# A change to a kernel

A Trainium2 kernel in raw Bass for eight cores. Each change is traced through the code before it is run; then its result is given, and at the end why.

## The inputs

From the reference program:

~~~python
kernel_name = 'mk_prb_d1_jaxref_2048_5bef3d'
def setup_inputs(seed: int = 0):
    np.random.seed(seed)
    _w = jnp.asarray
    def _L0_attn_setup():
        import jax, jax.numpy as jnp
        import numpy as np
        B, S, D = (2, 2048, 2048)
        H, NOPE, ROPE, VD, LORA = (16, 128, 64, 128, 512)
        GS, BASE = (128, 10000.0)
        def _fp4_fakequant(w):
            wt = w.T
            K, N = wt.shape
            g = wt.reshape(K // GS, GS, N)
            amax = jnp.clip(jnp.max(jnp.abs(g), axis=1, keepdims=True), 1e-08, None)
            ws = jnp.clip(g / amax * 6.0, -6.0, 6.0)
            q = jnp.round(ws * 2.0)
            deq = q / 2.0 * (amax / 6.0)
            return deq.reshape(K, N)
        def _apply_rope(x, cos, sin):
            xe, xo = (x[..., ::2], x[..., 1::2])
            re = xe * cos - xo * sin
            ro = xo * cos + xe * sin
            return jnp.stack([re, ro], axis=-1).reshape(x.shape)
        key = jax.random.key(seed)
        ks = jax.random.split(key, 6)
        std = 0.02
        x = jax.random.normal(ks[0], (B, S, D), dtype=jnp.float32)
        wq = _fp4_fakequant(jax.random.normal(ks[1], (H * (NOPE + ROPE), D), dtype=jnp.float32) * std)
        wkv_a = _fp4_fakequant(jax.random.normal(ks[2], (LORA + ROPE, D), dtype=jnp.float32) * std)
        wkv_b = _fp4_fakequant(jax.random.normal(ks[3], (H * (NOPE + VD), LORA), dtype=jnp.float32) * std)
        wo = _fp4_fakequant(jax.random.normal(ks[4], (D, H * VD), dtype=jnp.float32) * std)
        return {'x': x, 'wq': wq, 'wkv_a': wkv_a, 'wkv_b': wkv_b, 'wo': wo}
    _L0_attn_in = _L0_attn_setup()
    def _L0_ffn_setup():
        import jax, jax.numpy as jnp
        import numpy as np
        B, T, D, F, E, K = (2, 1024, 2048, 768, 16, 2)
        key = jax.random.key(seed)
        k0, k1, k2, k3, k4 = jax.random.split(key, 5)
        scale = 0.02
        return {'x': jax.random.normal(k0, (B, T, D), dtype=jnp.float32), 'router_w': jax.random.normal(k1, (D, E), dtype=jnp.float32) * scale, 'gate_w': jax.random.normal(k2, (E, D, F), dtype=jnp.float32) * scale, 'up_w': jax.random.normal(k3, (E, D, F), dtype=jnp.float32) * scale, 'down_w': jax.random.normal(k4, (E, F, D), dtype=jnp.float32) * scale}
    _L0_ffn_in = _L0_ffn_setup()
    _d = {
        "L0_attn_x": _L0_attn_in["x"],
        "L0_attn_wq": _L0_attn_in["wq"],
        "L0_attn_wkv_a": _L0_attn_in["wkv_a"],
        "L0_attn_wkv_b": _L0_attn_in["wkv_b"],
        "L0_attn_wo": _L0_attn_in["wo"],
        "L0_ffn_router_w": _L0_ffn_in["router_w"],
        "L0_ffn_gate_w": _L0_ffn_in["gate_w"],
        "L0_ffn_up_w": _L0_ffn_in["up_w"],
        "L0_ffn_down_w": _L0_ffn_in["down_w"],
    }
    _x0 = _d["L0_attn_x"]
    _d["L0_attn_x"] = jax.random.normal(jax.random.fold_in(jax.random.key(seed), 1), (8, 2048, 2048), dtype=_x0.dtype)
    del _x0
    return _d
~~~

## The kernel

This version passes the check below. Parts that the changes do not touch are left out, as marked.

~~~python
import numpy as np
from contextlib import ExitStack
import concourse.bass as bass
import concourse.mybir as mybir
from concourse.bass_utils import run_bass_kernel_spmd
F32 = mybir.dt.float32
BF16 = mybir.dt.bfloat16
I32 = mybir.dt.int32
AF = mybir.ActivationFunctionType
ALU = mybir.AluOpType
AX = mybir.AxisListType
S = 2048
D = 2048
H = 16
# ... lines 15 to 21 left out
ND = 16
NFC = 6
SCALE = float(1.0 / np.sqrt(NOPE + ROPE))
MAGIC = 12582912.0
TWO_PI = 6.283185307179586
CW1 = 6.28125
# ... lines 28 to 37 stand in the diff
NW = 6
NGU = 3
NDR = 3
# ... lines 41 to 45 left out
def slot_n(s):
    return CBIG if s < NBIG else 128
def row_tiles(s):
    return [(0, 128), (128, 128), (256, CBIG - 256)] if s < NBIG else [(0, 128)]
def slot_row(s):
    return s * CBIG if s < NBIG else SROW0 + (s - NBIG) * 128
TAIL_AT, TAIL_N = 256, CBIG - 256
def slot_tiles(s, dc):
    if s >= NBIG:
        return [0]
    return [0, 128, TAIL_AT] if dc % 2 else [0, 128]
def n_aux(u):
    return {"K": 1, "V": 1, "G": 2, "X": 2}[u[0]] if u[0] != "D" else len(slot_tiles(u[1], u[2]))
STEPS = [(h, g, i) for h in range(H) for g in range(4) for i in range(4)]
def kv_units(st):
# ... lines 61 to 63 left out
    if h + 1 < H and k >= 8 and k % 2 == 0:
        out.append(("K", h + 1, (k - 8) // 2))
    if h % 2 == 1 and h + 1 < H and k < 8:
        out.append(("V", (h + 1) // 2, k))
    return out
def unit_cost(u):
    big = u[1] < NBIG
    if u[0] == "G":
        return 4.5 if big else 2.0
    if u[0] == "X":
# ... lines 74 to 82 left out
    moe = [("X", SEQ[0], tl) for tl in range(len(row_tiles(SEQ[0])))]
# ... lines 84 to 110 left out
AUX = {}
# ... lines 112 to 118 left out
XU = [u for u in ORDER if u[0] == "X"]
# ... lines 120 to 144 left out
def pair_no(G, k):
    h, g = divmod(G, 4)
# ... lines 147 to 159 stand in the diff
def schedule():
    streams = {
        "S": [("S", h, g, i, c) for h, g, i in STEPS for c in range(g + 1)],
        "T": [("T", G, k) for G in range(4 * H) for k in range(pairs(G))],
        "O": [("O", G, k) for G in range(4 * H) for k in range(pairs(G))],
# ... lines 165 to 168 left out
    free = {"PE": 0.0, "ACT": 0.0, "DVE": 0.0}
    order = {"PE": [], "ACT": [], "DVE": []}
    waiting = {"ACT": [], "DVE": []}
    moves = []
    loads = [0.0]
    work = {"S": 0.0, "U": 0.0}
    def pe_work(x):
        if x[0] == "S":
# ... lines 177 to 186 left out
    def weights_at(what, big, span):
        t = max(loads[0], free["PE"] + 1.2) + (span if big else 0.3)
# ... lines 189 to 232 left out
                o = last_aux(("X", u[1], len(row_tiles(u[1])) - 1))
# ... lines 234 to 239 left out
    def then(x):
        if x[0] == "S":
# ... lines 242 to 259 left out
        elif x[0] == "O":
            if x == last_pair(x[1]):
                waiting["ACT"].append((("oS", x[1]), ("oS", x[1]), 0.6, [x]))
        else:
            _, u, b = x
            a, big = AUX[u] + b, u[0] in "KV" or u[1] < NBIG
            if u[0] == "X":
                m = row_tiles(u[1])[u[2]][1] / 128
                waiting["ACT" if b else "DVE"].append((("E", a), ("E", u, b), (1.0 if b else 0.68) * m + 0.02, [x]))
                if b and X_NO[u] + NXR < len(XU):
# ... lines 270 to 276 stand in the diff
                else:
                    waiting["DVE"].append((("E", a), ("E", u, 1), w, [x, ("E", a - 1)]))
                    if G_NO[u] + NGU < len(GU):
                        weights_at(("gu", G_NO[u] + NGU), GU[G_NO[u] + NGU][1] < NBIG, 8.5)
            else:
                waiting["ACT"].append((("E", a), ("E", u, b), 0.6, [x]))
                if u[0] == "D" and b == n_aux(u) - 1:
                    j = D_NO[u]
                    for f in ([j] if u[1] >= NBIG else [] if u[2] % 2 == 0 else [j - 1, j]):
                        if f + NDR < len(DU):
                            weights_at(("dd", f + NDR), DU[f + NDR][1] < NBIG, 6.5)
# ... lines 288 to 291 left out
    while any(at[k] < len(streams[k]) for k in streams) or waiting["ACT"] or waiting["DVE"]:
        best = None
        for e in ("ACT", "DVE"):
            kinds = set()
            for op in waiting[e]:
                r = ready(op[3]) if op[1][0] not in kinds else None
                kinds.add(op[1][0])
                if r is not None:
                    start = max(r, free[e])
# ... lines 301 to 303 left out
        for k in streams:
            if at[k] < len(streams[k]):
                r = ready(needs(streams[k][at[k]]))
                if r is not None:
                    heads[k] = max(r, free["PE"])
        if heads and (best is None or min(heads.values()) < best[0]):
            now = min(heads.values())
            able = [k for k in heads if heads[k] <= now + 0.05]
            scores, units = work["S"] / total["S"], work["U"] / total["U"]
            if "S" in able and scores <= units:
                k = "S"
# ... lines 315 to 318 left out
            elif "U" in able and (units <= scores + 0.004 or "S" not in able):
                k = "U"
            else:
                k = "S"
# ... lines 323 to 326 left out
            free["PE"] = now + pe_work(x)
            end[x] = free["PE"]
            order["PE"].append(x)
# ... lines 330 to 335 stand in the diff
            free[e] = start + op[2]
            end[op[0]] = free[e]
# ... lines 338 to 345 stand in the diff
PE_ORDER, ACT_ORDER, DVE_ORDER, SP_ORDER, SPAN = schedule()
def build_nc():
    nc = bass.Bass("TRN2", target_bir_lowering=False)
    x = nc.dram_tensor("x", [S, D], F32, kind="ExternalInput").ap()
    wq = nc.dram_tensor("wq", [24, 128, 2048], F32, kind="ExternalInput").ap()
# ... lines 351 to 357 left out
    out = nc.dram_tensor("out", [S, D], F32, kind="ExternalOutput").ap()
    xn_d = nc.dram_tensor("xn_d", [S, D], BF16).ap()
    xs_d = nc.dram_tensor("xs_d", [ROWS, D], BF16).ap()
    ys_d = nc.dram_tensor("ys_d", [ROWS, D], BF16).ap()
    qn_d = nc.dram_tensor("qn_d", [H, 128, S], BF16).ap()
    qr_d = nc.dram_tensor("qr_d", [H // 2, 128, S], BF16).ap()
    o_d = nc.dram_tensor("o_d", [4, 128, H * 512], BF16).ap()
    with ExitStack() as Gs:
        EG = Gs.enter_context
        def sem(name):
            return EG(nc.semaphore(name))
        def sems(name, n):
            return [EG(nc.semaphore(f"{name}{k}")) for k in range(n)]
        s_inv, s_id, s_pc, s_tidx, s_zt = sem("inv"), sem("ident"), sem("pconst"), sem("tidx"), sem("zt")
        s_xt, s_xst, s_xr = sems("xt", 3), sems("xst", 4), sems("xr", 2)
        s_zero, s_sc = sem("zero"), sems("sc", 2)
        s_w, s_rwl = sems("w", NW), sem("rwl")
        s_var, s_rstd, s_xn, s_tp, s_xte = sem("var"), sem("rstd"), sem("xn"), sem("tp"), sem("xte")
        s_rt, s_q, s_qe, s_sw, s_rot = sem("rt"), sem("q"), sem("qe"), sem("sw"), sem("rot")
        s_args, s_tab, s_M, s_rk, s_e2, s_pos = (sem("args"), sem("tab"), sem("M"), sem("rk"),
                                                 sem("e2"), sem("pos"))
        s_rows = sem("rows")
        s_dlt, s_qst, s_qrst = sem("dlt"), sems("qst", 2), sem("qrst")
        s_endA, s_endB, s_stored = sem("endA"), sem("endB"), sem("stored")
        s_S, s_max, s_exp, s_dif, s_d, s_norm = (sem("S"), sem("max"), sem("exp"), sem("dif"),
                                                 sem("d"), sem("norm"))
        s_T, s_Te, s_av, s_oe = sem("T"), sem("Te"), sem("av"), sem("oe")
# ... lines 385 to 391 stand in the diff
        s_W, s_fin, s_base, s_tile = sem("W"), sem("fin"), sem("base"), sem("tile")
        cT = EG(nc.sbuf_tensor("cT", [128, 4 * 2048], BF16))
        kr = EG(nc.sbuf_tensor("kr", [128, 2048], BF16))
        guring = [EG(nc.sbuf_tensor(f"guring{k}", [128, 4096], BF16)) for k in range(NGU)]
        xT = [EG(nc.sbuf_tensor(f"xT{k}", [128, ND * CBIG], BF16)) for k in range(2)]
# ... lines 397 to 399 left out
        kT0 = EG(nc.sbuf_tensor("kT0", [128, 2048], BF16))
        qn0 = EG(nc.sbuf_tensor("qn0", [128, 2048], BF16))
        vS0 = EG(nc.sbuf_tensor("vS0", [128, NT * 256], BF16))
        oT0 = [kT0[:, h * 512:(h + 1) * 512] for h in range(4)] + [qn0[:, h * 512:(h + 1) * 512] for h in range(4)] \
# ... lines 404 to 413 left out
        with ExitStack() as As:
            EA = As.enter_context
# ... lines 416 to 422 stand in the diff
            qst = [vS0[:, 0:2048], ddring[2][:, 0:2048]]
            qrst = vS0[:, 2048:4096]
            qA = [EA(nc.sbuf_tensor(f"qA{k}", [128, 512], BF16)) for k in range(2)]
            rt1 = EA(nc.sbuf_tensor("rt1", [128, 512], F32))
            rt2 = EA(nc.sbuf_tensor("rt2", [128, 512], F32))
            inv = EA(nc.sbuf_tensor("inv", [128, 2], F32))
            eps = EA(nc.sbuf_tensor("eps", [128, 1], F32))
            stat = EA(nc.sbuf_tensor("stat", [128, 24], F32))
            mv = [EA(nc.sbuf_tensor(f"mv{k}", [128, 2], F32)) for k in range(3)]
            rs = [EA(nc.sbuf_tensor(f"rs{k}", [128, 1], F32)) for k in range(3)]
            swapM = EA(nc.sbuf_tensor("swapM", [128, 128], BF16))
            strictU = EA(nc.sbuf_tensor("strictU", [128, 128], BF16))
            onesM = EA(nc.sbuf_tensor("onesM", [128, 128], BF16))
# ... lines 436 to 442 stand in the diff
            lg = EA(nc.sbuf_tensor("lg", [128, 256], F32))
            oh1 = EA(nc.sbuf_tensor("oh1", [128, 256], F32))
            oh2 = EA(nc.sbuf_tensor("oh2", [128, 256], F32))
            tA = EA(nc.sbuf_tensor("tA", [128, 256], F32))
            tB = EA(nc.sbuf_tensor("tB", [128, 256], F32))
            tC = EA(nc.sbuf_tensor("tC", [128, 256], F32))
            Mb = EA(nc.sbuf_tensor("Mb", [128, 256], BF16))
            tot = EA(nc.sbuf_tensor("tot", [128, 256], F32))
            inc = EA(nc.sbuf_tensor("inc", [128, 256], F32))
            rank = lg
            v16 = [EA(nc.sbuf_tensor(f"v16_{k}", [128, 16], F32)) for k in range(24)]
            m1, m2, kk, dlt, e2 = v16[0], v16[1], v16[2], v16[3], v16[4]
            psT = [EA(nc.psum_tensor(f"psTA{k}", [128, 1024], BF16)) for k in range(2)]
            psR = EA(nc.psum_tensor("psR", [128, 512], F32))
            psQ = [EA(nc.psum_tensor(f"psQ{k}", [128, 512], F32)) for k in range(4)]
            psW_ = EA(nc.psum_tensor("psSw", [128, 512], F32))
# ... lines 459 to 465 stand in the diff
                for m in range(5):
                    front.append(("L", nb, m))
# ... lines 468 to 473 left out
            def rot_no(hp, nb):
                return 4 + 4 * hp + nb
            @block.sync
            def _(sy):
# ... lines 478 to 496 left out
                sy.sem_inc(s_endA, 1)
            @block.gpsimd
            def _(g):
# ... lines 500 to 502 left out
                g.affine_select(out=ident[:], in_=ident[:], compare_op=ALU.not_equal, fill=1.0, base=0,
                                pattern=[[-1, 128]], channel_multiplier=1).then_inc(s_id, 1)
# ... lines 505 to 513 left out
                g.affine_select(out=identNeg[:], in_=identNeg[:], compare_op=ALU.not_equal, fill=NEG_BIG,
                                base=0, pattern=[[-1, 128]], channel_multiplier=1)
                g.affine_select(out=upperT[:], in_=upperT[:], compare_op=ALU.is_ge, fill=1.0, base=0,
                                pattern=[[-1, 128]], channel_multiplier=1)
                g.affine_select(out=strictU[:], in_=strictU[:], compare_op=ALU.is_gt, fill=0.0, base=0,
                                pattern=[[1, 128]], channel_multiplier=-1)
                g.drain()
                for half in range(2):
                    lo = half * 64
                    g.affine_select(out=swapM[:, lo:lo + 32], in_=swapM[:, lo:lo + 32],
                                    compare_op=ALU.not_equal, fill=1.0, base=-(lo + 32),
                                    pattern=[[-1, 32]], channel_multiplier=1)
                    g.affine_select(out=swapM[:, lo + 32:lo + 64], in_=swapM[:, lo + 32:lo + 64],
                                    compare_op=ALU.not_equal, fill=1.0, base=-lo,
                                    pattern=[[-1, 32]], channel_multiplier=1)
                g.iota(evi[:], pattern=[[0, 16], [1, 16]], base=0, channel_multiplier=0,
                       allow_small_or_imprecise_dtypes=True)
                g.iota(rev[:], pattern=[[0, 16], [-1, 16]], base=16, channel_multiplier=0,
# ... lines 532 to 538 stand in the diff
                g.memset(seg[:].rearrange("p (e t) -> p e t", t=16)[:, :, 0:1], 0.0)
                g.drain().then_inc(s_pc, 1)
                g.wait_ge(s_xn, 1)
                g.dma_start(rwb[:], rw).then_inc(s_rwl, 16)
                for k in range(5):
                    g.wait_ge(s_xn, 1 + k // 2)
                    g.dma_start(wring[k][:], wkva[k]).then_inc(s_w[k], 16)
                g.wait_ge(s_xn, 9)
                g.dma_start(wring[5][:], wq[0]).then_inc(s_w[5], 16)
                g.dma_start(wkb[0][:], wkvb[0]).then_inc(s_wkb[0], 16)
                g.wait_ge(s_xn, NT)
                g.iota(xt[0][:], pattern=[[1, 2048]], base=0, channel_multiplier=0,
                       allow_small_or_imprecise_dtypes=True).then_inc(s_tidx, 1)
                tile = 0
                for n in range(NW, 29):
                    old = n - NW
                    g.wait_ge(s_q, 15 + old + 1 if old < 5 else q_no(old - 5, 3) + 1)
                    g.dma_start(wring[n % NW][:], wq[n - 5]).then_inc(s_w[n % NW], 16)
                    if n >= 14 and tile < NT:
# ... lines 558 to 560 left out
                        for i in (tile, tile + 1):
                            g.wait_ge(s_xr[i % 2], 16 * (i // 2 + 1))
                            g.indirect_dma_start(
                                out=xs_d, out_offset=bass.IndirectOffsetOnAxis(ap=pos1[:, i:i + 1], axis=0),
                                in_=xnb[i % 2], in_offset=None).then_inc(s_sc[i % 2], 16)
                            g.indirect_dma_start(
                                out=xs_d, out_offset=bass.IndirectOffsetOnAxis(ap=pos2[:, i:i + 1], axis=0),
# ... lines 568 to 580 left out
                g.sem_inc(s_endA, 1)
            @block.tensor
            def _(t):
                t.wait_ge(s_id, 1)
                for f in front:
# ... lines 586 to 607 left out
                    else:
# ... lines 609 to 614 left out
                        for dc in range(ND):
                            ii = t.matmul(psQ[n % 4][:], wring[m][:, dc * 128:(dc + 1) * 128],
                                          xnt(dc, nb * 512, 512), start=(dc == 0), stop=(dc == ND - 1))
                        ii.then_inc(s_q, 1)
                def swap_key(nb):
                    t.wait_ge(s_rot, nb)
                    t.matmul(psW_[:], swapM[:], kr[:, nb * 512:(nb + 1) * 512], start=True,
                             stop=True).then_inc(s_sw, 1)
                def swap_q(k, nb):
                    t.wait_ge(s_qe, q_no(k, nb) + 1)
                    t.wait_ge(s_rot, rot_no(CB[k][1], nb))
                    t.matmul(psW_[:], swapM[:], qA[nb % 2][:], start=True, stop=True).then_inc(s_sw, 1)
                t.wait_ge(s_pc, 1)
                for k, (kind, idx) in enumerate(CB):
                    n = 5 + k
                    t.wait_ge(s_w[n % NW], 16 * (n // NW + 1))
                    for nb in range(4):
                        t.wait_ge(s_qe, q_no(k, nb) - 3)
                        for dc in range(ND):
                            ii = t.matmul(psQ[q_no(k, nb) % 4][:], wring[n % NW][:, dc * 128:(dc + 1) * 128],
# ... lines 635 to 638 left out
                        if kind == "r" and nb >= 1:
                            swap_q(k, nb - 1)
                        if k >= 1 and CB[k - 1][0] == "r" and nb == 0:
                            swap_q(k - 1, 3)
                    if k == 2:
# ... lines 644 to 650 stand in the diff
                def rstd(i):
                    a.wait_ge(s_var, i + 1)
# ... lines 653 to 656 left out
                for f in front:
                    if f[0] == "T":
                        i = f[1]
                        for half in range(2):
# ... lines 661 to 663 left out
                            a.activation(dst, psT[half][:].rearrange("p (dc c) -> p dc c", c=128),
                                         AF.Copy).then_inc(s_xte, 1)
                        if i + 1 < NT:
                            rstd(i + 1)
                    elif f[0] == "L":
# ... lines 669 to 673 left out
                        a.activation(dst, psQ[n % 4][:], AF.Copy).then_inc(s_qe, 1)
# ... lines 675 to 679 left out
                for k, (kind, idx) in enumerate(CB):
                    for nb in range(4):
                        n = q_no(k, nb)
                        a.wait_ge(s_q, n + 1)
                        if kind == "n":
                            if nb == 0 and idx >= 2:
                                a.wait_ge(s_qst[idx % 2], 16 * (idx // 2))
                            a.activation(qst[idx % 2][:, nb * 512:(nb + 1) * 512], psQ[n % 4][:], AF.Copy,
                                         scale=SCALE).then_inc(s_qe, 1)
                        else:
                            a.wait_ge(s_rot, rot_no(idx, nb) - 1)
                            a.activation(qA[nb % 2][:], psQ[n % 4][:], AF.Copy,
                                         scale=SCALE).then_inc(s_qe, 1)
                        if nb == 2 and k >= 1 and CB[k - 1][0] == "r":
                            a.wait_ge(s_rot, rot_no(CB[k - 1][1], 3) + 1)
                            a.dma_start(qr_d[CB[k - 1][1]], qrst).then_inc(s_qrst, 16)
                    if kind == "n":
                        a.wait_ge(s_qe, q_no(k, 3) + 1)
                        a.dma_start(qn_d[idx], qst[idx % 2]).then_inc(s_qst[idx % 2], 16)
# ... lines 699 to 709 stand in the diff
                def stats(i):
                    v.wait_ge(s_xt[i % 3], 16 * (i // 3 + 1))
# ... lines 712 to 724 left out
                def over_t(col):
                    return col[:].unsqueeze(1).to_broadcast([128, 16, 16])
                def over_e(col):
                    return col[:].unsqueeze(2).to_broadcast([128, 16, 16])
# ... lines 729 to 773 left out
                v.tensor_reduce(out=m2[:], in_=te(tC[:]), axis=AX.X, op=ALU.max)
                v.drain()
                v.tensor_tensor(out=dlt[:], in0=m2[:], in1=m1[:], op=ALU.subtract).then_inc(s_dlt, 1)
                v.tensor_tensor(out=te(tA[:]), in0=te(tC[:]), in1=over_e(m2), op=ALU.is_equal)
                v.drain()
                v.tensor_tensor(out=tB[:], in0=tA[:], in1=rev[:], op=ALU.mult)
                v.drain()
                v.tensor_reduce(out=kk[:], in_=te(tB[:]), axis=AX.X, op=ALU.max)
# ... lines 782 to 786 left out
                for nb in range(4):
# ... lines 788 to 792 left out
                    v.tensor_tensor(out=kr[:, ks], in0=rt1[:], in1=rt2[:], op=ALU.add).then_inc(s_rot, 1)
# ... lines 794 to 800 left out
                cnt, Fn, rem, hi, gr0, hi2, lo = v16[5:12]
                SF, SA, SB, bst, idx_, grt, cc = v16[12:19]
                sst, T_, B1, Dl, x1 = v16[19:24]
                v.tensor_copy(cnt[:].unsqueeze(2), inc[:].rearrange("p (e t) -> p e t", t=16)[:, :, 15:16])
# ... lines 805 to 815 stand in the diff
                v.tensor_tensor(out=rem[:], in0=cnt[:], in1=T_[:], op=ALU.subtract)
                v.drain()
# ... lines 818 to 823 left out
                v.tensor_tensor_scan(out=SF[:], data0=one16[:], data1=Fn[:], initial=0.0,
# ... lines 825 to 830 left out
                v.tensor_tensor(out=bst[:], in0=SF[:], in1=Fn[:], op=ALU.subtract)
# ... lines 832 to 841 left out
                v.scalar_tensor_tensor(out=grt[:], in0=idx_[:], scalar=float(NBIG), in1=gr0[:],
# ... lines 843 to 925 left out
                for hp in range(H // 2):
                    for nb in range(4):
                        qs = slice(nb * 512, (nb + 1) * 512)
                        v.wait_ge(s_sw, rot_no(hp, nb) + 1)
                        if nb == 0 and hp >= 1:
                            v.wait_ge(s_qrst, 16 * hp)
# ... lines 932 to 934 left out
                        v.tensor_tensor(out=qrst[:, qs], in0=rt1[:], in1=rt2[:], op=ALU.add).then_inc(s_rot, 1)
                v.drain().then_inc(s_endA, 1)
        with ExitStack() as Bs:
            EB = Bs.enter_context
# ... lines 939 to 941 left out
            qr = [EB(nc.sbuf_tensor(f"qr{k}", [128, 2048], BF16)) for k in range(2)]
            Pg = [EB(nc.sbuf_tensor(f"Pg{k}", [128, 4 * 2048], BF16)) for k in range(2)]
            PT = EB(nc.sbuf_tensor("PT", [128, NT * 512], BF16))
            oS = [EB(nc.sbuf_tensor(f"oS{k}", [128, 512], BF16)) for k in range(2)]
# ... lines 946 to 951 left out
            hT = [EB(nc.sbuf_tensor(f"hT{k}", [128, NFC * CBIG], BF16)) for k in range(2)]
            th = [EB(nc.sbuf_tensor(f"th{k}", [128, CBIG], F32)) for k in range(2)]
            tg = [EB(nc.sbuf_tensor(f"tg{k}", [128, CBIG], F32)) for k in range(2)]
# ... lines 955 to 957 left out
            psO = EB(nc.psum_tensor("psO", [128, 512], F32))
            psX = [EB(nc.psum_tensor(f"psX{k}", [128, 512], F32)) for k in range(NX)]
            psXb = [psX[k][:].bitcast(BF16) for k in range(NX)]
            def xT_half(s, tl, half):
                n, (off, m) = slot_n(s), row_tiles(s)[tl]
                return xT[SEQ_NO[s] % 2][:, half * 8 * n:(half + 1) * 8 * n].rearrange(
                    "p (c r) -> p c r", r=n)[:, :, off:off + m]
# ... lines 965 to 979 stand in the diff
                        out=guring[j % NGU][:], out_offset=None, in_=gu[u[2]],
                        in_offset=bass.IndirectOffsetOnAxis(ap=rowi[:, u[1]:u[1] + 1], axis=0),
                        bounds_check=last_row, oob_is_err=False).then_inc(s_gu[j % NGU], 16)
                def load_dd(j):
                    u = DU[j]
                    g.indirect_dma_start(
                        out=ddring[j % NDR][:], out_offset=None, in_=dd[u[2]],
# ... lines 987 to 992 stand in the diff
                        j = G_NO[u]
                        if u == ("G", SEQ[-1], 0):
                            for v in (("K", H - 1, 3), ("V", H // 2 - 1, 7), XU[-2], XU[-1]):
# ... lines 996 to 1003 left out
                    elif u[0] == "D":
                        j = D_NO[u]
                        o = last_aux(u)
                        frees = [j] if u[1] >= NBIG else [] if u[2] % 2 == 0 else [j - 1, j]
# ... lines 1008 to 1012 left out
                    elif u[0] == "K" and u[1] >= 2 and u[1] % 2 == 0 and u[2] == 3:
                        p = u[1] // 2 + 1
                        if p < H // 2:
# ... lines 1016 to 1029 left out
            def _(sy):
# ... lines 1031 to 1050 left out
                def load_q(h):
# ... lines 1052 to 1055 left out
                    sy.dma_start(qr[h % 2][lo:lo + 64, :], qr_d[h // 2][lo:lo + 64, :]).then_inc(s_qr[h % 2], 16)
                def store_o(G):
                    sy.wait_ge(s_oe, G + 1)
                    sy.dma_start(o_d[G % 4][:, G // 4 * 512:(G // 4 + 1) * 512],
                                 oS[G % 2][:]).then_inc(s_ost[G % 2], 16)
# ... lines 1061 to 1069 stand in the diff
                load_q(1)
                for m in SP_ORDER:
                    if m[0] == "xr":
                        load_rows(m[1])
                    elif m[0] == "y":
                        store_y(m[1], m[2])
# ... lines 1076 to 1088 stand in the diff
            @block.tensor
            def _(t):
                def score(h, g, i, c):
# ... lines 1092 to 1094 left out
                    if g == 0 and i == 0:
                        t.wait_ge(s_qn[h % 2], 16 * (h // 2 + 1))
                        t.wait_ge(s_qr[h % 2], 16 * (h // 2 + 1))
                        if h == 0:
                            t.wait_ge(s_qz, 1)
# ... lines 1100 to 1107 left out
                    ii = t.matmul(ps[:, 0:w], qr[h % 2][:, k * 128:(k + 1) * 128],
# ... lines 1109 to 1112 left out
                def unit(u, b):
# ... lines 1114 to 1126 left out
                    elif kind == "V":
                        _, p, tp = u
# ... lines 1129 to 1154 left out
                            o = AUX[("X", s, len(row_tiles(s)) - 1)]
# ... lines 1156 to 1199 left out
                def values(G, k):
                    h, g = divmod(G, 4)
                    t.wait_ge(s_Te, pair_no(G, k) + 1)
                    if k == 0:
                        t.wait_ge(s_oe, G)
# ... lines 1205 to 1215 left out
                for x in PE_ORDER:
                    if x[0] == "S":
# ... lines 1218 to 1226 left out
            def _(a):
# ... lines 1228 to 1242 left out
                def empty(u, b):
# ... lines 1244 to 1250 left out
                        _, h, nb = u
                        dst, src = kT[h % 2][:, nb * 512:(nb + 1) * 512], psX[o % NX][:]
# ... lines 1253 to 1258 stand in the diff
                        src = psXb[o % NX][:, 0:8 * m].rearrange("p (c r) -> p c r", r=m)
                    a.wait_ge(s_ar[o % NX], aux_count(o))
                    a.activation(dst, src, AF.Copy).then_inc(s_af[o % NX], 1)
                def spread(G):
                    h, g = divmod(G, 4)
                    a.wait_ge(s_dif, 3 * h + g)
                    a.activation(dex[G % 2][:, 0:4 * (g + 1)], dex[G % 2][:, 0:4 * (g + 1)], AF.Exp).then_inc(s_d, 1)
# ... lines 1266 to 1273 stand in the diff
                        exps(x[1], x[2], x[3], x[4])
                    elif x[0] == "dex":
                        spread(x[1])
                    elif x[0] == "oS":
# ... lines 1278 to 1284 left out
            def _(v):
# ... lines 1286 to 1289 left out
                def finalize(G):
                    h, g = divmod(G, 4)
                    v.wait_ge(s_exp, chunks_upto(G))
                    if g == 0:
                        v.reciprocal(fct[G % 2][:, 0:4].unsqueeze(2), tc4(smx[G % 2], 0))
# ... lines 1295 to 1300 left out
                    v.tensor_reduce(out=nm[:], in_=f, axis=AX.X, op=ALU.add)
# ... lines 1302 to 1304 left out
                    v.tensor_tensor(out=f, in0=tc(dex[G % 2], g),
                                    in1=rc[:].unsqueeze(2).to_broadcast([128, 4, g + 1]), op=ALU.mult)
                    v.drain()
                def biggest(h, g, i, c):
                    G, cn = 4 * h + g, chunk_no(h, g, i, c)
                    v.wait_ge(s_S, cn + 1)
                    v.reduce_max(nmx[G % 2][:, i * 4 + c:i * 4 + c + 1], psS[cn % NS][:, 0:width(g, i, c)],
                                 axis=AX.X, negate=True).then_inc(s_max, 1)
# ... lines 1313 to 1321 left out
                def differ(G):
                    g = G % 4
                    v.drain()
                    v.tensor_reduce(out=nm[:], in_=tc4(nmx[G % 2], g), axis=AX.X, op=ALU.min)
                    v.drain()
                    v.tensor_tensor(out=tc(dex[G % 2], g), in0=nm[:].unsqueeze(2).to_broadcast([128, 4, g + 1]),
                                    in1=tc4(nmx[G % 2], g), op=ALU.subtract).then_inc(s_dif, 1)
                def empty(u, b):
                    o = AUX[u] + b
                    if u[0] == "X":
# ... lines 1332 to 1349 left out
                def evac(G, k):
# ... lines 1351 to 1355 left out
                    else:
                        a0, b0 = j * 128, (j + 1) * 128
                        v.tensor_copy(PT[:, 2 * k * 512 + a0:(2 * k + 1) * 512], psP[pr % 2][:, a0:512])
# ... lines 1359 to 1364 stand in the diff
                    elif x[0] == "dif":
                        differ(x[1])
# ... lines 1367 to 1375 left out
        with ExitStack() as Cs:
            EC = Cs.enter_context
            oT1 = EC(nc.sbuf_tensor("oT1", [128, H * 512], BF16))
# ... lines 1379 to 1382 left out
            oTs = [oT0, [oT1[:, h * 512:(h + 1) * 512] for h in range(H)]]
            BLK = [(i, c) for c in range(4) for i in range(4)] + [(i, c) for i in range(4, NT) for c in range(4)]
            @block.gpsimd
            def _(g):
                g.wait_ge(s_endB, 3)
                g.wait_ge(s_stored, 1)
                for i in range(NT):
                    if i >= 4:
                        g.wait_ge(s_base, i - 3)
                    g.indirect_dma_start(
                        out=y1[i % 4][:], out_offset=None, in_=ys_d,
                        in_offset=bass.IndirectOffsetOnAxis(ap=pos1[:, i:i + 1], axis=0)).then_inc(s_y1[i % 4], 16)
                    g.indirect_dma_start(
                        out=y2[i % 4][:], out_offset=None, in_=ys_d,
                        in_offset=bass.IndirectOffsetOnAxis(ap=pos2[:, i:i + 1], axis=0)).then_inc(s_y2[i % 4], 16)
            @block.sync
            def _(sy):
                sy.wait_ge(s_endB, 3)
                sy.dma_start(oT1[:], o_d[1]).then_inc(s_ot[1], 16)
                for i in range(4):
                    sy.dma_start(xp[i][:], x[i * 128:(i + 1) * 128, :]).then_inc(s_xp[i], 16)
                for i in range(NT):
                    if i in (4, 8):
                        n = i // 4 + 1
                        sy.wait_ge(s_W, 4 * i)
                        if n == 2:
                            for dst, b, e in ((kT0[:], 0, 4), (qn0[:], 4, 8), (vS0[:], 8, 16)):
                                sy.dma_start(dst, o_d[2][:, b * 512:e * 512]).then_inc(s_ot[2], 16)
                        else:
                            sy.dma_start(oT1[:], o_d[3]).then_inc(s_ot[3], 16)
# ... lines 1413 to 1427 left out
            def _(t):
                t.wait_ge(s_endB, 3)
                for u, (i, c) in enumerate(BLK):
# ... lines 1431 to 1437 stand in the diff
                        t.wait_ge(s_fin, u - 7)
                    for h in range(H):
                        q0 = (i % 4) * 128
                        ii = t.matmul(psW[u % 8][:], oTs[(i // 4) % 2][h][:, q0:q0 + 128],
                                      wos[4 * c + h // 4][:, h % 4 * 512:(h % 4 + 1) * 512],
                                      start=(h == 0), stop=(h == H - 1))
# ... lines 1444 to 1472 left out
def _host_prep(wq, wkv_a, wkv_b, wo, rw, gw, uw, dw):
# ... lines 1474 to 1477 left out
    nope = [blocks(wq[:, 192 * h:192 * h + 128]) for h in range(H)]
    rope = []
    for hp in range(H // 2):
        cols = []
        for b in (2 * hp * 192, (2 * hp + 1) * 192):
            cols += [b + 128 + 2 * i for i in range(32)] + [b + 128 + 2 * i + 1 for i in range(32)]
        rope.append(blocks(wq[:, cols]))
# ... lines 1485 to 1491 stand in the diff
    for p in range(H // 2):
        h0, h1 = 2 * p * 256, (2 * p + 1) * 256
        kk = [blocks(wkv_b[:, b:b + 128]) for b in (h0, h1)]
        vv = blocks(np.concatenate([wkv_b[:, b + 128:b + 256] for b in (h0, h1)], axis=1))
        wkvb_.append(np.concatenate(kk + [vv], axis=1))
    wo_ = wo.reshape(H, 128, 4, 512).transpose(2, 1, 0, 3).reshape(4, 128, 4, 2048).transpose(0, 2, 1, 3)
# ... lines 1498 to 1503 left out
    invc = np.stack([inv_freq[p % 32], np.where(p % 64 < 32, -1.0, 1.0)], axis=1).astype(np.float32)
    m = {"wq": c32(np.stack(wq_)), "wkva": c32(np.stack(wkva_)), "wkvb": c32(np.stack(wkvb_)),
# ... lines 1506 to 1511 left out
def kernel(L0_attn_x, L0_attn_wq, L0_attn_wkv_a, L0_attn_wkv_b, L0_attn_wo,
# ... lines 1513 to 1525 left out
    return np.stack([np.asarray(r["out"]) for r in res.results], axis=0)
~~~

## The check

Each version is built for the chip and then run in the instruction-level simulator with its race detector on. The run must end, and the outputs must be finite and agree with the reference within bounds. A version can fail by a data race, a semaphore race, a deadlock, NaN or inf, wrong values, a read of memory that it has not written, or a refusal by the build. The simulator fills memory that was never written with NaN and refuses most reads of bytes that still belong to an earlier tile.

## Change 1, to the kernel above

~~~diff
--- before.py
+++ after.py
@@ -28,10 +28,11 @@
 CW2 = float(np.float32(TWO_PI - CW1))
 NEG_BIG = -1e30
 LN_EPS = 1e-5
-CBIG = 320
+CBIG = 288
 NBIG = 16
-NSML = 13
+NSML = 14
 NSLOT = NBIG + NSML
+NTHR = 2048 // CBIG
 ROWS = NBIG * CBIG + NSML * 128
 SROW0 = NBIG * CBIG
 SKIP_ROW = 1.0e6
@@ -147,13 +148,15 @@
     return 20 * h + g * (g + 1) + k
 def width(g, i, c):
     return 512 if c < g else (i + 1) * 128
+def o_stores(G):
+    return G // 2 - (1 if G % 2 == 0 and G > 4 * H - 4 else 0)
 def pairs(G):
     return 2 * (G % 4 + 1)
 HAND_OVER = 0.12
 def piece_work(u, b):
     kind = u[0]
     if kind == "G":
-        return 2.26 if u[1] < NBIG else 0.98
+        return 2.05 if u[1] < NBIG else 0.98
     if kind == "D":
         return 1.5 if u[1] < NBIG and slot_tiles(u[1], u[2])[b] == TAIL_AT else 1.32
     return {"K": 0.88, "V": 0.98, "X": 0.52}[kind]
@@ -270,7 +273,7 @@
                     end[("xr", X_NO[u] + NXR)] = free["PE"] + 4.0
                     moves.append((free["PE"], ("xr", X_NO[u] + NXR)))
             elif u[0] == "G":
-                w = 0.49 if big else 0.27
+                w = 0.46 if big else 0.27
                 if b == 0:
                     waiting["ACT"].append((("th", G_NO[u]), ("th", u), w - 0.04, [x]))
                     waiting["DVE"].append((("E", a), ("E", u, 0), w, [("th", G_NO[u])]))
@@ -330,6 +333,8 @@
             then(x)
             if k == "S" and x[2:] == (3, 3, 3) and x[1] + 2 < H:
                 moves.append((free["PE"], ("q", x[1] + 2)))
+            if k == "S" and x[1:] == (H - 2, 3, 3, 3):
+                moves.append((free["PE"], ("oT",)))
         else:
             start, r, e, op = best
             waiting[e].remove(op)
@@ -338,8 +343,6 @@
             order[e].append(op[1])
             if op[1][0] == "oS":
                 moves.append((free[e], ("o", op[1][1])))
-                if op[1][1] == 4 * (H - 1) + 1:
-                    moves.append((free[e], ("oT",)))
             if op[1][0] == "E" and op[1][1][0] == "D":
                 moves.append((free[e], ("y", op[1][1], op[1][2])))
     return order["PE"], order["ACT"], order["DVE"], [m for t, m in sorted(moves, key=lambda x: x[0])], max(free.values())
@@ -385,7 +388,7 @@
         s_ost = sems("ost", 2)
         s_ar, s_af, s_th = sems("ar", NX), sems("af", NX), sem("th")
         s_qn, s_qr, s_wkb, s_xrow = sems("qn", 2), sems("qr", 2), sems("wkb", 2), sems("xrow", NXR)
-        s_qz = sem("qz")
+        s_qz, s_vfree = sem("qz"), sem("vfree")
         s_gu, s_dl, s_yst = sems("gu", NGU), sems("dl", NDR), sems("yst", NYB)
         s_wo, s_ot = sems("wo", 4), sems("ot", 4)
         s_y1, s_y2, s_xp, s_out = sems("y1", 4), sems("y2", 4), sems("xp", 4), sems("out", 4)
@@ -416,7 +419,7 @@
             xnT = EA(nc.sbuf_tensor("xnT", [128, ND * 2048], BF16))
             xt = [guring[k][:].bitcast(F32) for k in range(3)]
             xnb = [xrow[0][:], xrow[1][:], kT0[:], qn0[:]]
-            wring = [xT[0][:, 0:2048], xT[0][:, 2560:4608], xT[1][:, 0:2048], xT[1][:, 2560:4608],
+            wring = [xT[0][:, 0:2048], xT[0][:, 2304:4352], xT[1][:, 0:2048], xT[1][:, 2304:4352],
                      ddring[0][:, 0:2048], ddring[1][:, 0:2048]]
             rwb = EA(nc.sbuf_tensor("rwb", [128, ND * NE], BF16))
             cosT, sinT = kT0, qn0
@@ -436,7 +439,7 @@
             evi = EA(nc.sbuf_tensor("evi", [128, 256], F32))
             rev = EA(nc.sbuf_tensor("rev", [128, 256], F32))
             bidx = EA(nc.sbuf_tensor("bidx", [128, 256], F32))
-            thr = EA(nc.sbuf_tensor("thr", [128, 96], F32))
+            thr = EA(nc.sbuf_tensor("thr", [128, 16 * NTHR], F32))
             pidx = EA(nc.sbuf_tensor("pidx", [128, 1], F32))
             one16 = EA(nc.sbuf_tensor("one16", [128, 16], F32))
             seg = EA(nc.sbuf_tensor("seg", [128, 256], F32))
@@ -459,7 +462,7 @@
             CB = [("n", 0), ("n", 1)]
             for hp in range(6):
                 CB += [("n", 2 * hp + 2), ("n", 2 * hp + 3), ("r", hp)]
-            CB += [("n", 14), ("r", 6), ("n", 15), ("r", 7)]
+            CB += [("r", 6), ("n", 14), ("r", 7), ("n", 15)]
             front = [("T", i) for i in range(4)]
             for nb in range(4):
                 front.append(("R", nb))
@@ -532,7 +535,7 @@
                        allow_small_or_imprecise_dtypes=True)
                 g.iota(bidx[:], pattern=[[1, 16], [0, 16]], base=0, channel_multiplier=0,
                        allow_small_or_imprecise_dtypes=True)
-                g.iota(thr[:], pattern=[[0, 16], [CBIG, 6]], base=CBIG, channel_multiplier=0,
+                g.iota(thr[:], pattern=[[0, 16], [CBIG, NTHR]], base=CBIG, channel_multiplier=0,
                        allow_small_or_imprecise_dtypes=True)
                 g.iota(pidx[:], pattern=[[0, 1]], base=0, channel_multiplier=1,
                        allow_small_or_imprecise_dtypes=True)
@@ -644,7 +647,6 @@
                         t.wait_ge(s_M, 1)
                         t.matmul(psR[:, 0:256], strictU[:], Mb[:], start=True, stop=True)
                         t.matmul(psR[:, 256:512], onesM[:], Mb[:], start=True, stop=True).then_inc(s_rk, 1)
-                swap_q(len(CB) - 1, 3)
                 t.drain().then_inc(s_endA, 1)
             @block.scalar
             def _(a):
@@ -699,11 +701,6 @@
                     if k == 0:
                         a.wait_ge(s_dlt, 1)
                         a.activation(e2[:], dlt[:], AF.Exp).then_inc(s_e2, 1)
-                a.wait_ge(s_rot, rot_no(H // 2 - 1, 3) + 1)
-                a.dma_start(qr_d[H // 2 - 1], qrst).then_inc(s_qrst, 16)
-                a.wait_ge(s_qst[0], 16 * 8)
-                a.wait_ge(s_qst[1], 16 * 8)
-                a.wait_ge(s_qrst, 16 * 8)
                 a.drain().then_inc(s_endA, 1)
             @block.vector
             def _(v):
@@ -805,11 +802,11 @@
                 v.drain()
                 v.tensor_tensor(out=te(rank[:]), in0=te(psR[:, 0:256]),
                                 in1=tB[:].rearrange("p (e t) -> p t e", t=16), op=ALU.add)
-                th6 = tA[:, 0:96].rearrange("p (e k) -> p e k", k=6)
-                v.tensor_tensor(out=th6, in0=cnt[:].unsqueeze(2).to_broadcast([128, 16, 6]),
-                                in1=thr[:].rearrange("p (e k) -> p e k", k=6), op=ALU.is_ge)
-                v.drain()
-                v.tensor_reduce(out=Fn[:], in_=th6, axis=AX.X, op=ALU.add)
+                thn = tA[:, 0:16 * NTHR].rearrange("p (e k) -> p e k", k=NTHR)
+                v.tensor_tensor(out=thn, in0=cnt[:].unsqueeze(2).to_broadcast([128, 16, NTHR]),
+                                in1=thr[:].rearrange("p (e k) -> p e k", k=NTHR), op=ALU.is_ge)
+                v.drain()
+                v.tensor_reduce(out=Fn[:], in_=thn, axis=AX.X, op=ALU.add)
                 v.drain()
                 v.tensor_scalar(out=T_[:], in0=Fn[:], scalar1=float(CBIG), scalar2=None, op0=ALU.mult)
                 v.drain()
@@ -965,15 +962,12 @@
             NG = 4 * H
             wos = [wkb[0][:], wkb[1][:], xrow[0][:], xrow[1][:]] \
                 + [guring[k][:, c:c + 2048] for k in range(3) for c in (0, 2048)] \
-                + [xT[k][:, c:c + 2048] for k in range(2) for c in (0, 2560)] \
+                + [xT[k][:, c:c + 2048] for k in range(2) for c in (0, 2304)] \
                 + [ddring[k][:, 0:2048] for k in range(2)]
             @block.gpsimd
             def _(g):
                 last_row = g.to_reg(NE * 128 - 1)
                 g.wait_ge(s_endA, 5)
-                g.memset(qr[0][64:128, :], 0.0)
-                g.memset(qr[1][0:64, :], 0.0)
-                g.drain().then_inc(s_qz, 1)
                 def load_gu(j):
                     u = GU[j]
                     g.indirect_dma_start(
@@ -987,6 +981,8 @@
                         in_offset=bass.IndirectOffsetOnAxis(ap=rowi[:, u[1]:u[1] + 1], axis=0),
                         bounds_check=last_row, oob_is_err=False).then_inc(s_dl[j % NDR], 16)
                 for j in range(NDR):
+                    if j == 2:
+                        g.wait_ge(s_vfree, 1)
                     load_dd(j)
                 for u in ORDER:
                     if u[0] == "G":
@@ -1061,9 +1057,14 @@
                 def first_outputs():
                     sy.wait_ge(s_S, chunks_upto(4 * H - 5))
                     sy.wait_ge(s_ost[0], 16 * (2 * (H - 2) + 1))
+                    sy.wait_ge(s_oe, 4 * (H - 2))
                     for dst, b, e in ((kT0[:, 0:2048], 0, 4), (qn0[:, 0:2048], 4, 8), (vS0[:, 0:7 * 512], 8, 15)):
                         sy.dma_start(dst, o_d[0][:, b * 512:e * 512]).then_inc(s_ot[0], 16)
                 sy.wait_ge(s_endA, 5)
+                sy.wait_ge(s_qst[0], 16 * 8)
+                sy.wait_ge(s_qst[1], 16 * 8)
+                sy.wait_ge(s_qrst, 16 * 8)
+                sy.sem_inc(s_vfree, 1)
                 load_q(0)
                 for x in range(NXR):
                     load_rows(x)
@@ -1076,13 +1077,12 @@
                     elif m[0] == "q":
                         load_q(m[1])
                     elif m[0] == "o":
-                        store_o(m[1])
+                        if m[1] != NG - 4:
+                            store_o(m[1])
                     else:
                         first_outputs()
-                sy.wait_ge(s_ost[0], 16 * (NG // 2 - 1))
-                sy.dma_start(oT0[H - 1], o_d[0][:, (H - 1) * 512:]).then_inc(s_ot[0], 16)
                 for k in range(2):
-                    sy.wait_ge(s_ost[k], 16 * (NG // 2))
+                    sy.wait_ge(s_ost[k], 16 * o_stores(NG + k))
                 for k in range(NYB):
                     sy.wait_ge(s_yst[k], y_stores(k, N_Y))
                 sy.sem_inc(s_stored, 1)
@@ -1253,6 +1253,8 @@
                     elif kind == "V":
                         _, p, tp = u
                         dst, src = vS[p % 2][:, tp * 512:(tp + 1) * 512], psX[o % NX][:]
+                        if (p, tp) == (0, 0):
+                            a.wait_ge(s_vfree, 1)
                     else:
                         m = row_tiles(u[1])[u[2]][1]
                         dst = xT_half(u[1], u[2], 1)
@@ -1266,8 +1268,8 @@
                 def outputs(G):
                     a.wait_ge(s_av, pair_no(G + 1, 0) if G + 1 < NG else 20 * H)
                     if G >= 2:
-                        a.wait_ge(s_ost[G % 2], 16 * (G // 2))
-                    a.activation(oS[G % 2][:], psO[:], AF.Copy).then_inc(s_oe, 1)
+                        a.wait_ge(s_ost[G % 2], 16 * o_stores(G))
+                    a.activation(oT0[H - 1] if G == NG - 4 else oS[G % 2][:], psO[:], AF.Copy).then_inc(s_oe, 1)
                 a.wait_ge(s_endA, 5)
                 for x in ACT_ORDER:
                     if x[0] == "exp":
@@ -1359,6 +1361,9 @@
                         v.tensor_copy(PT[:, (2 * k + 1) * 512 + b0:(2 * k + 2) * 512],
                                       psP[pr % 2][:, 512 + b0:1024]).then_inc(s_Te, 1)
                 v.wait_ge(s_endA, 5)
+                v.memset(qr[0][64:128, :], 0.0)
+                v.memset(qr[1][0:64, :], 0.0)
+                v.drain().then_inc(s_qz, 1)
                 for x in DVE_ORDER:
                     if x[0] == "max":
                         biggest(x[1], x[2], x[3], x[4])
@@ -1431,7 +1436,7 @@
                     if i < 4 and i % 4 == 0:
                         t.wait_ge(s_wo[c], 64)
                     if u == 0:
-                        t.wait_ge(s_ot[0], 64)
+                        t.wait_ge(s_ot[0], 48)
                     elif i >= 4 and i % 4 == 0 and c == 0:
                         t.wait_ge(s_ot[i // 4], 48 if i == 8 else 16)
                     if u >= 8:
@@ -1485,7 +1490,7 @@
     wq_ = nope[0:2]
     for hp in range(6):
         wq_ += [nope[2 * hp + 2], nope[2 * hp + 3], rope[hp]]
-    wq_ += [nope[14], rope[6], nope[15], rope[7]]
+    wq_ += [rope[6], nope[14], rope[7], nope[15]]
     pe = [LORA + 2 * i for i in range(32)] + [LORA + 2 * i + 1 for i in range(32)]
     wkva_ = [blocks(wkv_a[:, m * 128:(m + 1) * 128]) for m in range(4)] + [blocks(wkv_a[:, pe + pe])]
     wkvb_ = []
~~~

### Trace

1. Hunks in order.
 - Constants: CBIG 288, NSML 14, new NTHR = 2048 // 288 = 7; ROWS and SROW0 follow.
 - `o_stores` is new; cost numbers in `piece_work` and `w` move (schedule only).
 - `("oT",)` moves from an oS event to the score piece (H-2, 3, 3, 3).
 - New semaphore `s_vfree`.
 - `wring` and `wos` offsets go from 2560 to 2304 in xT.
 - `thr` becomes 112 columns, with the iota and `thn` to match.
 - CB tail and host `wq_` tail are reordered.
 - Phase A: PE loses its last `swap_q`; ACT loses the last qr store and the waits on `s_qst` and `s_qrst`.
 - Phase B: memsets of qr go from GpSimd to DVE; GpSimd waits `s_vfree` before `load_dd(2)`; SP waits the stores and increments `s_vfree`; ACT waits it before V (0,0).
 - Group NG-4 is written straight to `oT0[H - 1]`, its store is skipped, and the count on `s_ot[0]` goes from 64 to 48.

2. Sizes. xT has 16*288 = 4608 columns; 2304 + 2048 = 4352 fits, and 0:2048 does not meet 2304. `thr` holds 16*7 = 112 columns, `tA[:, 0:112]` lies inside 256. The thresholds run 288, 576, ..., 2016; the largest count of 2048 gives Fn = 7, so seven suffice. `row_tiles` gives a tail of 32 rows at 256. How the two tails of a D pair are packed is in lines left out.

3. Slots. 4096 assignments over 16 experts average 256, so an expert typically needs one big slot, or a full big slot and a small one. The lines that assign slots are mostly left out; nothing printed shows the 16 and 14 slots to be short.

4. CB tail. CB starts with 2 entries (k = 0, 1), then six triples fill k = 2..19, the last triple being ("n",12), ("n",13), ("r",5), so k = 19 is ("r", 5). The new tail is k = 20 ("r",6), 21 ("n",14), 22 ("r",7), 23 ("n",15). The host order rope[6], nope[14], rope[7], nope[15] agrees, so weights match. But two "r" entries now stand next to each other, 19 and 20; before, an "n" followed every "r" except the last. Question: does the ring of qA, rotation and qrst store tolerate that?

5. PE at k = 20. For nb = 0 the projection is issued, then `swap_q(k - 1, 3)` runs for k = 19, waiting `s_rot >= rot_no(5, 3)` = 4 + 20 + 3 = 27. That needs rotations 0..26, of which 26 is (5, 2). (5, 2) depends on `swap_q(19, 2)`, issued at k = 19, nb = 3. This closes: PE gets through, and DVE can do rotation 27, which is (5, 3), and raise s_rot to 28.

6. ACT at k = 20, kind "r", idx 6. The wait is `a.wait_ge(s_rot, rot_no(idx, nb) - 1)`, with rot_no(6, nb) = 28 + nb.
 - nb = 0: needs 27, met.
 - nb = 1: needs 28, met after rotation (5, 3).
 - nb = 2: needs 29. That requires rotation number 28, namely (6, 0), to be done.
 Only after this wait and the activation does the loop reach `if nb == 2 and k >= 1 and CB[k - 1][0] == "r":`, where it waits `s_rot >= rot_no(5, 3) + 1` = 28 and issues `a.dma_start(qr_d[CB[k - 1][1]], qrst).then_inc(s_qrst, 16)` for hp = 5.

7. DVE at hp = 6, nb = 0. It waits `s_sw`, then `if nb == 0 and hp >= 1: v.wait_ge(s_qrst, 16 * hp)`, that is 96. The stores issued so far are hp = 0..4, one each at the entry after its "r", giving 80. The sixth increment is the hp = 5 store of step 6. So DVE waits for the store, the store is behind the ACT activation of (20, nb = 2), and that activation waits for DVE's rotation (6, 0). This is a cycle.

8. Could another increment break it? s_rot is raised in the printed code by the `kr` add (four times) and the `qrst` add (once per rotation), and `rot_no` counts exactly these. s_qrst is raised only by ACT's stores, the one in the loop being the only one left. The order inside the nb body is printed in full, with the wait and activation before the store. Each engine issues its waits in its own program order, so ACT cannot reach the store early. Check against the old order: k = 19 ("r",5), k = 20 ("n",14) has no s_rot wait before its nb = 2 activation, so the hp = 5 store went out and DVE got 96. The same held for ("r",6) followed by ("n",15), and the last store came after the loop. The old CB therefore runs, the new one stops. At k = 22, 23 the new order would be fine: "n" 15 follows "r" 7 and carries both its last swap (nb = 0) and its store (nb = 2), which also makes the removed tail code redundant.

9. Does PE help? At k = 20, nb = 1, PE issues `swap_q(20, 0)`, which waits s_rot >= 28 and qe of (20, 0); both come. So s_sw for (6, 0) arrives and DVE stands at the s_qrst wait alone. Later projections on PE stop at `s_qe`, and GpSimd's weight loads stop at `s_q`. endA never reaches 5.

10. The rest, briefly.
 - `s_vfree`: SP waits both qst sums at 128 and qrst at 128 before the increment. vS0 (first V evacuation) and ddring[2] (`load_dd(2)`) wait on it, and `load_q` follows the same waits on SP.
 - qr memset: DVE drains, then increments s_qz; the PE wait at h = 0 stays. The memset covers the half that `load_q` does not write for that head (the slice line is left out).
 - Group NG-4 = 60: `o_stores(62)` = 31 - 1 = 30, `o_stores(64)` = 31, and `o_stores(NG + 1)` = 32; these agree with the skipped store. oT0[15] is the last 512 columns of vS0, and group 60 is written there once, by ACT. `s_ot[0]` gets three loads, 48.
 These look sound but lie after the stop.

11. Weighing. The cycle ACT (k = 20, nb = 2) -> DVE rotation (6, 0) -> qr store of hp 5 -> ACT depends on no timing and no data, and it sits in phase A ahead of every phase B change. No build check printed is crossed by the new operands, and no earlier hunk gives a race before that point. The forecast is a hang in phase A, with no output produced.

Verdict before the run: it deadlocks (chance of passing: 3 in 100).

### Result

The version deadlocked.

~~~text
DeadlockException: Deadlock detected!
simulate(): machine quiescent with 5 timeline(s) still parked — deadlock:
  Core 0: ACT waits for DVE, DVE waits for ACT.
  Core 0: ACT is stuck at I-3473 (EventSemaphore, just before kernel.py:693): rot (Sem133) is 28 and must be >= 29. DVE I-4024 (TensorTensor, kernel.py:932) would add 1, but comes 4 instructions after I-4020, where DVE is stuck; 7 more instructions would add to it.
  Core 0: DVE is stuck at I-4020 (EventSemaphore, just before kernel.py:929): qrst (Sem144) is 80 and must be >= 96. ACT I-3476 (DMACopy, kernel.py:697) would add 16, but comes 3 instructions after I-3473, where ACT is stuck; 2 more instructions would add to it.
  Core 0: SP is stuck at I-4671 (EventSemaphore): endA (Sem145) is 2 and must be >= 5. ACT I-3518 (Drain, just after kernel.py:700) would add 1, but comes 45 instructions after I-3473, where ACT is stuck; 2 more instructions would add to it.
  Core 0: PL is stuck at I-4066 (EventSemaphore, just before kernel.py:979): endA (Sem145) is 2 and must be >= 5. ACT I-3518 (Drain, just after kernel.py:700) would add 1, but comes 45 instructions after I-3473, where ACT is stuck; 2 more instructions would add to it.
  Core 0: PE is stuck at I-2810 (EventSemaphore, just before kernel.py:629): rot (Sem133) is 28 and must be >= 29. DVE I-4024 (TensorTensor, kernel.py:932) would add 1, but comes 4 instructions after I-4020, where DVE is stuck; 7 more instructions would add to it.
~~~

## Trying a fix

Steps 6 and 7 found this: ACT's `rot` 28 against 29 is the (20, nb 2) activation wait, DVE's `qrst` 80 against 96 the missing store of pair 5. That store must be issued before the activation's wait; this keeps both reordered lists. The other parked engines follow.

~~~diff
--- before.py
+++ after.py
@@ -684,4 +684,7 @@
                         n = q_no(k, nb)
                         a.wait_ge(s_q, n + 1)
+                        if nb == 2 and k >= 1 and CB[k - 1][0] == "r":
+                            a.wait_ge(s_rot, rot_no(CB[k - 1][1], 3) + 1)
+                            a.dma_start(qr_d[CB[k - 1][1]], qrst).then_inc(s_qrst, 16)
                         if kind == "n":
                             if nb == 0 and idx >= 2:
@@ -693,7 +696,4 @@
                             a.activation(qA[nb % 2][:], psQ[n % 4][:], AF.Copy,
                                          scale=SCALE).then_inc(s_qe, 1)
-                        if nb == 2 and k >= 1 and CB[k - 1][0] == "r":
-                            a.wait_ge(s_rot, rot_no(CB[k - 1][1], 3) + 1)
-                            a.dma_start(qr_d[CB[k - 1][1]], qrst).then_inc(s_qrst, 16)
                     if kind == "n":
                         a.wait_ge(s_qe, q_no(k, 3) + 1)
~~~

At k = 20, nb = 2 the store needs only `s_rot` 28, already reached; it brings `s_qrst` to 96, DVE does rotation (6, 0), and ACT's wait for 29 passes. PE has already issued `swap_q(20, 0)`. Store count and buffer waits stay the same. The main risk is a fault in phase B that the hang hid: the slot sizes, the early `("oT",)` move or the direct write to `oT0[H - 1]`, all partly resting on left-out lines. Chance of passing: 82 in 100.

The patched version passed the check.

The pass confirms that issuing the store before the activation's wait ends the cycle, with every hunk of the change kept; the patched version was not run on a chip. It is a cure. It gives up an overlap: where an "n" entry follows an "r", its `nb == 2` activation now also comes after the last rotation of the pair; only at `("r", 6)` did the store have to go ahead of the activation's wait. The hunks of phase B are not proven one by one.

## Why change 1 failed

The rule that decides the case is that each engine takes its waits in its own program order, so a store cannot release another engine while it stands behind a wait for that engine's later work. It comes from the code's waits and the order of the loop body; the message confirms it.

In the kernel before the change an "n" entry followed every "r" except the last, whose store came after the loop; an "n" has no `s_rot` wait before its activation.

A chip would hang too: the code's waits form the cycle, and the Trainium skill's page on debugging hangs names an unsatisfiable set of semaphore waits as a usual cause.

The trace in hindsight. The verdict before the run was right, and steps 6 and 7 decided it.

Step 9 is right that PE does not break the cycle, but it names two stops falsely. It says that later projections on PE "stop at `s_qe`"; the message has PE stuck on rot, 28 against 29. That is the wait in `swap_q(20, 1)`, `rot_no(6, 1)` = 29, issued at nb = 2. It also says that GpSimd's weight loads "stop at `s_q`"; the message has Pool past all of them, at its endA wait, because the last load (n = 28, old = 22) waits only for the projections of k = 17.

Steps 2, 3 and 10 rested partly on left-out lines: tail packing, slot assignment and the `load_q` slices. The patched version keeps all of those changes and passes, which settles these doubts for the simulator and the inputs of the check only.

To carry over. When the order of a work list is changed, check each new pair of neighbours: if an entry's flush is issued inside the next entry's loop, run that loop's waits by hand and see whether they need work that itself waits for the flush.
